# A change to a kernel

A Trainium2 kernel in raw Bass. Each change is traced through the code before it is run; then its result is given, and at the end why.

## The inputs

The reference program's inputs, by name, type and shape:

~~~text
x: float32 [8, 512, 256]
condB_tauraws: float32 [8]
cond_256: float32 [8, 64]
condB_bn2: float32 [8]
cond_1024: float32 [8, 256]
itok_B_0_2: int32 [8]
L0_cond_tau_ctx: float32 []
L0_cond_Wg: float32 [256, 512]
L0_cond_bg: float32 [256]
L0_cond_Wn1: float32 [64, 256]
L0_cond_bn1: float32 [64]
L0_cond_Wsoma: float32 [256, 256]
L0_cond_bsoma: float32 [256]
L0_cond_Wtemp: float32 [256, 256]
L0_cond_btemp: float32 [256]
L0_cond_Wout: float32 [256, 256]
L0_cond_gamma: float32 [256]
L0_cond_beta: float32 [256]
L1_cond_expert_wi: float32 [4, 256, 1024]
L1_cond_expert_wo: float32 [4, 1024, 256]
L1_cond_share_wi: float32 [3, 256, 1024]
L1_cond_share_wo: float32 [3, 1024, 256]
L1_cond_gate_vecs: float32 [3, 4]
L1_cond_gate_w1: float32 [1024, 256]
L1_cond_gate_w2: float32 [256, 4]
~~~

## The kernel

This version passes the check below. Parts that the changes do not touch are left out, as marked.

~~~python
from contextlib import ExitStack
import numpy as np
import concourse.bass as bass
from concourse import mybir
ALU = mybir.AluOpType
ACT = mybir.ActivationFunctionType
F32 = mybir.dt.float32
F32R = mybir.dt.float32r
I32 = mybir.dt.int32
AX_X = mybir.AxisListType.X
P = 128
B, T, E = 8, 512, 256
CT = E // P
D = 8
# ... lines 15 to 28 left out
NU = 4
TT = T // P
LN_EPS = 1e-5
W_N1, W_N2, W_GATE, W_SUM, W_SOMA, W_TEMP, W_OUT, W_ALL = np.cumsum(
    [0, CT * P, P, CT * E, CT * E, CT * E, CT * E, CT * E]).tolist()
W_PARTS = (slice(0, W_GATE), slice(W_GATE, W_SOMA), slice(W_SOMA, W_TEMP), slice(W_TEMP, W_ALL))
# ... lines 35 to 99 left out
HALF = T // 2
# ... lines 101 to 130 left out
def build(nc, x, w_ctx, params, types_row, types_all, shared_wi, shared_wo, expert_wi, expert_wo,
# ... lines 132 to 136 left out
    with ExitStack() as ctx:
        def sb(name, shape, dt=F32):
            return ctx.enter_context(nc.sbuf_tensor(name, shape, dt))
        def sem(name):
            return ctx.enter_context(nc.semaphore(name))
        def sems(name, n):
            return [sem(f"{name}{i}") for i in range(n)]
# ... lines 144 to 150 left out
        wc_hi = sb("wc_hi", [P, W_ALL], F32R)
        wc_lo = sb("wc_lo", [P, W_ALL], F32R)
# ... lines 153 to 162 left out
        alpha = sb("alpha", [P, D + 1])
# ... lines 164 to 181 left out
        normed = sb("normed", [P, TT, E])
# ... lines 183 to 186 left out
        gpart = sb("gpart", [P, E])
        gw2 = sb("gw2", [P, 4, E])
# ... lines 189 to 198 left out
        rstd = sb("rstd", [P, TT])
        eps = sb("eps", [P, 1])
        warmth = sb("warmth", [P, 1])
        ps_up = [ctx.enter_context(nc.psum_tensor(f"ps_up{i}", [P, T], F32)) for i in range(NU)]
        ps_down = [ctx.enter_context(nc.psum_tensor(f"ps_down{i}", [P, T], F32)) for i in range(CT)]
        ps_aux = [ctx.enter_context(nc.psum_tensor(f"ps_aux{i}", [P, T], F32)) for i in range(2)]
# ... lines 205 to 210 stand in the diff
        ones_ready = sem("ones_ready")
        alpha_exp = sem("alpha_exp")
        blend_ready = sem("blend_ready")
        wc_hi_ready = sem("wc_hi_ready")
        wc_ready = sems("wc_ready", len(W_PARTS))
        wi_loaded = sems("wi_loaded", 2)
        wo_loaded = sems("wo_loaded", 2)
        wi_landed = sems("wi_landed", 2)
        wo_landed = sems("wo_landed", 2)
        wi_kept = sems("wi_kept", 2)
        wo_kept = sems("wo_kept", 2)
        ex_loaded = sems("ex_loaded", 2)
        ex_hi_ready = sem("ex_hi_ready")
        ex_lo_ready = sem("ex_lo_ready")
        ex_kept = sems("ex_kept", 2)
# ... lines 226 to 235 left out
        aux_ready = sems("aux_ready", 2)
        aux_free = sems("aux_free", 2)
        x_loaded = sems("x_loaded", 2)
# ... lines 239 to 246 left out
        modb_loaded = sems("modb_loaded", 2)
# ... lines 248 to 279 left out
        last_stored = sems("last_stored", 2)
# ... lines 281 to 284 left out
        final_mixed = sems("final_mixed", 2)
        again_loaded = sems("again_loaded", 2)
# ... lines 287 to 302 left out
        open_modb_loaded = sems("open_modb_loaded", D - TURNED)
# ... lines 304 to 307 left out
        open_weights = sem("open_weights")
# ... lines 309 to 336 left out
        select = gpart[0:D, 0:OPEN_SPREAD * P].rearrange("d (s p) -> d s p", s=OPEN_SPREAD)
        raw_wc = y[:, :, :, :].rearrange("p i c t -> p (i c t)")
# ... lines 339 to 341 left out
        modt = gw2[:, 0, 0:TT * D].rearrange("p (t d) -> p t d", t=TT)
        scaled = [modb[:, i, :, :].rearrange("p d t -> p (d t)").rearrange("p (t e) -> p t e", t=TT) for i in range(2)]
        gpart_hi, gpart_lo = ct_hi[:, 0, 0:E], ct_lo[:, 0, 0:E]
        mod = normed[0:D, 0:T // E, :].rearrange("p t e -> p (t e)")
        open_mod_half = normed[0:D, T // E:2 * T // E, :].rearrange("p t e -> p (t e)")
# ... lines 347 to 354 left out
        turned = temporal[:, :, :].rearrange("p c (t a j) -> p a c t j", t=TT, a=4)
        def x_of(n):
            return xt[n % 2][:, :, :]
        def quarter(i):
            return slice(i * P // 4, (i + 1) * P // 4)
        def raw_part(i):
# ... lines 361 to 366 stand in the diff
            def run(b, parity, p, last, ending=None):
                for k in range(LAST_SLOTS if last else SLOTS):
                    if k == SLOTS:
                        p = ending
                    for s in p.steps(eng, k):
                        beside(s, k, p)
# ... lines 373 to 385 left out
        def slot_of(k, last):
# ... lines 387 to 389 left out
            return k, slice(0, T)
        again_wi = [(xg_hi, xg_lo), (ct_hi[:, :, :], ct_lo[:, :, :])]
        again_wo = [(wc_hi[:, 0:UT * E], wc_lo[:, 0:UT * E]),
# ... lines 393 to 401 left out
        def _(sp):
# ... lines 403 to 466 left out
            def load_x(m):
                if m > 1:
                    sp.wait_ge(x2_ready, (m - 1) * 2)
                sp.dma_start(x_of(m).rearrange("p c t -> p (c t)"), x[m]).then_inc(x_loaded[m % 2], 16)
# ... lines 471 to 494 left out
            def beside(step, k, p):
# ... lines 496 to 501 left out
                elif step.startswith("modb"):
# ... lines 503 to 505 left out
                    if q >= 2:
                        sp.wait_ge(ema_in, (n - 1) * (2 * D) + 4 * (q - 1))
# ... lines 508 to 513 left out
                elif step == "store1":
                    for c in range(CT):
                        sp.wait_ge(final_mixed[1], (NS + 1) * CT + c + 1)
                        sp.dma_start(out[f].rearrange("p (c t) -> p c t", c=CT)[:, c, half(1)], x2[:, p.f_parity, c, half(1)])\
                            .then_inc(last_stored[1], 16)
                elif step == "store":
                    sp.wait_ge(mixed, f * 8 + 8)
# ... lines 521 to 530 stand in the diff
            load_raw_wo(0)
            load_raw_wi(1)
            load_x(1)
            sp.dma_start(raw_part(3), w_ctx[0][:, W_PARTS[3]]).then_inc(wc_loaded[3], 16)
            load_raw_wo(1)
            sp.wait_ge(open_mod_ready, 1)
            sp.dma_start(open_mod_scratch, open_mod_half).then_inc(open_mod_stored, 16)
            sp.wait_ge(open_mod_stored, 16)
            for d in range(TURNED, D):
# ... lines 540 to 552 left out
        def _(pe):
# ... lines 554 to 557 left out
            def up_rest(ps, w_hi, parity, tokens):
                for c in range(CT):
                    mm = pe.matmul(ps, w_hi[c], x2_lo[:, parity, c, tokens], start=False, stop=c == CT - 1)
                return mm
            def up(b, at, parity, tokens=None, done=True, last=False):
# ... lines 563 to 590 left out
                mm = up_rest(ps, [weights(c)[0] for c in range(CT)], parity, tokens)
                if done:
                    mm.then_inc(up_done, 1)
            def down(b, at, last=False):
# ... lines 595 to 604 left out
                for c in range(CT):
# ... lines 606 to 619 left out
                    if SLOTS <= at < AGAIN:
                        bank = ps_aux[1][:, c * HALF:(c + 1) * HALF]
# ... lines 622 to 626 left out
                for bank, w, stop in banks:
                    mm = pe.matmul(bank, w, hid_lo[:, at % NU, tokens], start=False, stop=stop)
                mm.then_inc(down_done, 1)
# ... lines 630 to 637 left out
            def modulation(ps):
                at = slice(W_N2, W_N2 + P)
                pe.matmul(ps, wc_hi[:, at], modh_hi[:, :], start=True, stop=False)
                return pe.matmul(ps, wc_hi[:, at], modh_lo[:, :], start=False, stop=True)
            def project(p, stage, terms):
                for m in range(CT):
                    if later(p.aux[m][stage]):
                        pe.wait_ge(aux_free[m], p.aux[m][stage])
                    for i, (w, xh, xl) in enumerate(terms):
                        at = slice(w + m * P, w + (m + 1) * P)
# ... lines 648 to 655 stand in the diff
            def beside(step, k, p):
                n, f = p.n, p.f
                x_terms = lambda w: [(w + c * E, xg_hi[:, c, :], xg_lo[:, c, :]) for c in range(CT)]
                c_terms = lambda w: [(w + c * E, ct_hi[:, c, :], ct_lo[:, c, :]) for c in range(CT)]
                if step == "soma":
                    project(p, "soma", x_terms(W_SOMA))
                elif step == "mod_hidden":
# ... lines 663 to 665 left out
                    for c in range(CT):
                        at = slice(W_N1 + c * P, W_N1 + (c + 1) * P)
                        mm = product(ps_aux[0][:, :], wc_hi[:, at], wc_lo[:, at], xg_hi[:, c, :], xg_lo[:, c, :],
                                     c == 0, c == CT - 1)
                    mm.then_inc(aux_ready[0], 1)
                elif step == "mod":
                    if n == 1:
                        pe.wait_ge(open_soma1, CT)
                    pe.wait_ge(modh_split, n)
                    if n == 1:
                        pe.wait_ge(wc_ready[0], 1)
                    if later(p.aux[1]["mod"]):
                        pe.wait_ge(aux_free[1], p.aux[1]["mod"])
# ... lines 679 to 684 stand in the diff
                        gate_product(ps_aux[m], m, xh, xl, edge).then_inc(aux_ready[m], 1)
                elif step == "tgate":
                    if n == 1:
                        pe.wait_ge(wc_ready[3], 1)
                    pe.wait_ge(temp_hi_ready, n)
                    at = [[slice(W_TEMP + c * E + m * P, W_TEMP + c * E + (m + 1) * P) for c in range(CT)] for m in range(CT)]
                    for m in range(CT):
                        if later(p.aux[m]["tgate"]):
                            pe.wait_ge(aux_free[m], p.aux[m]["tgate"])
                        for c in range(CT):
                            pe.matmul(ps_aux[m][:, :], wc_hi[:, at[m][c]], ct_hi[:, c, :], start=c == 0, stop=False)
                            pe.matmul(ps_aux[m][:, :], wc_lo[:, at[m][c]], ct_hi[:, c, :], start=False, stop=False)
                    pe.wait_ge(temp_split, n)
                    for m in range(CT):
                        for c in range(CT):
                            mm = pe.matmul(ps_aux[m][:, :], wc_hi[:, at[m][c]], ct_lo[:, c, :], start=False, stop=c == CT - 1)
                        mm.then_inc(aux_ready[m], 1)
                elif step == "out":
                    pe.wait_ge(sg_hi_ready, n)
                    places = [(t, c, slice(t * P, (t + 1) * P), slice(W_OUT + c * E, W_OUT + (c + 1) * E))
                              for t in range(TT) for c in range(CT)]
                    for t, c, tok, at in places:
                        if t % 2 == 0 and c == 0 and later(p.aux[t // 2]["out"]):
                            pe.wait_ge(aux_free[t // 2], p.aux[t // 2]["out"])
                        place = ps_aux[t // 2][:, (t % 2) * E:(t % 2 + 1) * E]
                        pe.matmul(place, xg_hi[:, c, tok], wc_hi[:, at], start=t % 2 == 0 and c == 0, stop=False)
                        pe.matmul(place, xg_hi[:, c, tok], wc_lo[:, at], start=False, stop=False)
                    pe.wait_ge(sg_split, n)
                    for t, c, tok, at in places:
                        mm = pe.matmul(ps_aux[t // 2][:, (t % 2) * E:(t % 2 + 1) * E], xg_lo[:, c, tok], wc_hi[:, at],
                                       start=False, stop=t % 2 == 1 and c == CT - 1)
                        if t % 2 == 1 and c == CT - 1:
                            mm.then_inc(aux_ready[t // 2], 1)
                elif step == "turn":
                    pe.wait_ge(normed_ready, n)
                    for c in range(CT):
                        if later(p.aux[c]["turn"]):
                            pe.wait_ge(aux_free[c], p.aux[c]["turn"])
                        for t in range(TT):
                            mm = pe.transpose(ps_aux[c][:, t * P:(t + 1) * P], normed[:, t, c * P:(c + 1) * P], ident[:, :])
                        mm.then_inc(aux_ready[c], 1)
                elif step == "gate_hidden":
                    if later(p.aux[0]["gate_hidden"]):
                        pe.wait_ge(aux_free[0], p.aux[0]["gate_hidden"])
                    if final(f):
                        pe.wait_ge(gate_part, f * 8 + 8)
                        pe.matmul(ps_aux[0][:, 0:E], ones[:, :], gpart[:, :], start=True, stop=True).then_inc(aux_ready[0], 1)
# ... lines 732 to 743 left out
            def next_x_terms(bank, w, m):
# ... lines 745 to 750 left out
                for c in range(CT):
                    mm = context(bank[:, :], w + c * stride, x1_hi[:, c, :], x1_lo[:, c, :], c == 0, c == CT - 1, m)
# ... lines 753 to 762 left out
            def open_somas(m, tiles=range(CT)):
                for c in tiles:
                    mm = context(ps_down[m][:, :], W_SOMA + c * E, xg_hi[:, c, :], xg_lo[:, c, :], c == 0, c == CT - 1, m)
                if c == CT - 1:
                    mm.then_inc(open_soma, 1)
            def gates_back(c):
                pe.wait_ge(open_pre, CT)
                pe.wait_ge(gated_ready, c + 1)
                for t in range(TT):
                    mm = pe.transpose(ps_aux[t // 2][:, (t % 2) * E + c * P:(t % 2) * E + (c + 1) * P],
                                      gates[:, c, t * P:(t + 1) * P], ident[:, :])
                mm.then_inc(open_gates_back, 1)
            def turn_in(d):
# ... lines 776 to 780 left out
                for t in range(TT):
                    pe.wait_ge(open_scaled, i * TT + t + 1)
                    for c in range(CT):
                        mm = pe.transpose(ps_up[(d + 1) % 2 * CT + c][:, t * P:(t + 1) * P], scaled[i % 2][:, t, c * P:(c + 1) * P],
                                          ident[:, :])
                mm.then_inc(open_turned_in, 1)
            def open_gate(h):
                for c in range(CT):
                    pe.wait_ge(open_total, h * CT + c + 1)
                    for m in range(CT):
                        mm = pe.matmul((ps_aux, ps_up)[h][m][:, half(h)], late_wc[:, c * E + m * P:c * E + (m + 1) * P],
                                       open_total_of[:, c, half(h)], start=c == 0, stop=c == CT - 1)
                        if c == CT - 1:
                            mm.then_inc(open_tgate, 1)
            def open_project(h):
                for c in range(CT):
                    pe.wait_ge(open_sg, h * CT + c + 1)
                    for t in range(2):
                        mm = pe.matmul(ps_up[2 + h][:, t * E:(t + 1) * E], gates[:, c, (2 * h + t) * P:(2 * h + t + 1) * P],
                                       late_wc[:, CT * E + c * E:CT * E + (c + 1) * E], start=c == 0 and t == 0,
                                       stop=c == CT - 1 and t == 1)
                mm.then_inc(open_out, 1)
            def open_turn_back(h):
                bank = (ps_down[0], ps_up[2])[h]
                pe.wait_ge(open_total, 2 * CT)
                for t in range(2):
                    pe.wait_ge(open_normed, 2 * h + t + 1)
                    for c in range(CT):
                        mm = pe.transpose(bank[:, c * HALF + t * P:c * HALF + (t + 1) * P],
                                          normed[:, 2 * h + t, c * P:(c + 1) * P], ident[:, :])
                mm.then_inc(open_turn, 1)
            def opening():
                pe.wait_ge(ones_ready, 1)
                fill("x")
                pe.wait_ge(wc_loaded[0], 16)
                pe.wait_ge(x_loaded[0], 16)
                for c in range(CT):
# ... lines 818 to 826 stand in the diff
                pe.matmul(ps_up[1][:, :], raw_wc[0:H1, W_N2:W_N2 + P], modh[0:H1, :], start=True, stop=True).then_inc(open_mod, 1)
                pe.wait_ge(x_ready, 1)
                pe.wait_ge(wc_ready[1], 1)
                gate_product(ps_aux[1], 1, xg_hi_all, xg_lo_all).then_inc(open_wgate, 1)
                pe.wait_ge(open_select, OPEN_SPREAD)
                pe.wait_ge(mod_ready, 1)
# ... lines 833 to 835 left out
                for t in range(TT):
                    mm = pe.matmul(ps_up[1][:, t * D:(t + 1) * D], mod[:, t * P:(t + 1) * P], ident[0:D, 0:D], start=True,
                                   stop=True)
                mm.then_inc(open_modt_sum, 1)
                pe.wait_ge(wc_ready[2], 1)
# ... lines 841 to 853 left out
                pe.wait_ge(wc_loaded[3], 16)
# ... lines 855 to 858 left out
                next_x_terms(ps_aux[0], W_SOMA, 0).then_inc(open_x1_done, 1)
# ... lines 860 to 867 left out
                next_x_terms(ps_aux[1], W_SOMA, 1).then_inc(open_x1_done, 1)
# ... lines 869 to 873 left out
        def _(act):
            def hi(out_ap, in_ap):
                return act.activation(out_ap, in_ap, ACT.Copy)
            def both(t):
                return t[:, :, :]
            def wi_round(u):
# ... lines 880 to 884 left out
                hi(wi_hi[:, u % 2, :], raw_wi[:, u % 2, :]).then_inc(wi_hi_ready, 1)
            def wo_round(u):
# ... lines 887 to 891 left out
                hi(wo_hi[:, u % 2, :], raw_wo[:, u % 2, :]).then_inc(wo_hi_ready, 1)
            def late_weights_round():
                act.wait_ge(wc_loaded[3], 16)
                hi(wc_hi[:, W_PARTS[3]], late_wc).then_inc(wc_hi_ready, 1)
            def tile_round(j):
                act.wait_ge(ex_loaded[j % 2], 16 * (j // 2 + 1))
                if j == 1:
                    act.wait_ge(wc_ready[3], 1)
                hi(ex[:, j % 2, 0, :].bitcast(F32R), ex[:, j % 2, 1, :]).then_inc(ex_hi_ready, 1)
# ... lines 901 to 933 left out
            def beside(step, k, p):
                n, f = p.n, p.f
                if step == "next_x_hi":
                    act.wait_ge(x_loaded[(n + 1) % 2], ((n + 1) // 2 + 1) * 16)
                    hi(both(xg_hi), both(x_of(n + 1))).then_inc(x_hi_ready, 1)
# ... lines 939 to 943 left out
                elif step == "mod_hidden":
                    act.wait_ge(aux_ready[0], p.aux[0]["mod_hidden"] + 1)
                    act.activation(modh[:, :], ps_aux[0][:, :], ACT.Gelu, bias=col(C_BN1)).then_inc(aux_free[0], 1)
                    act.wait_ge(aux_free[0], p.aux[0]["mod_hidden"] + 1)
                    hi(modh_hi[:, :], modh[:, :]).then_inc(modh_hi_ready, 1)
# ... lines 949 to 963 left out
                elif step == "temp_hi":
                    act.wait_ge(ema_sum, (n - 1) * (2 * D) + 2 * D)
                    hi(both(ct_hi), both(temporal)).then_inc(temp_hi_ready, 1)
                elif step == "sg_hi":
                    act.wait_ge(sg_ready, (n - 1) * 2 + 2)
                    hi(both(xg_hi), both(gates)).then_inc(sg_hi_ready, 1)
# ... lines 970 to 979 left out
                elif step == "base":
                    act.wait_ge(gated_ready, n * CT + CT)
                    for c in range(CT):
                        act.activation(x_of(n)[:, c, :], x_of(n)[:, c, :], ACT.Identity, bias=col(C_BETA, c)).then_inc(base_ready, 1)
# ... lines 984 to 986 left out
                elif step == "x2_hi":
                    act.wait_ge(x2_ready, n * 2 + 2)
                    hi(both(x2_hi[:, p.n_parity, :, :]), both(x2[:, p.n_parity, :, :])).then_inc(x2_hi_ready, 1)
                elif step == "gate_part_hi":
                    act.wait_ge(gate_part, f * 8 + 8)
                    hi(gpart_hi, gpart[:, :]).then_inc(gate_part_hi_ready, 1)
# ... lines 993 to 999 left out
            def opening():
                act.wait_ge(par_loaded, 16)
                act.activation(alpha[:, :], par[:, C_TAU:C_TAU + D + 1], ACT.Exp).then_inc(alpha_exp, 1)
                act.wait_ge(consts_ready, 1)
                for c in range(CT):
                    act.activation(blend_w[:, c, :], par[:, C_BLEND + c * D:C_BLEND + (c + 1) * D], ACT.Exp,
                                   bias=soft[:, c:c + 1], accum_out=soft[:, 2 + c:3 + c]).then_inc(alpha_exp, 1)
                for t in range(TYPES):
                    act.activation(pairs[:, t, :], par[:, C_GV + t * NE:C_GV + (t + 1) * NE], ACT.Exp,
                                   bias=soft[:, 4 + t:5 + t], scale=10.0, accum_out=soft[:, 7 + t:8 + t])\
                        .then_inc(alpha_exp, 1)
                fetch_table(ACT.Gelu)
                act.wait_ge(x_loaded[0], 16)
                hi(both(xg_hi), both(x_of(0))).then_inc(x_hi_ready, 1)
# ... lines 1014 to 1021 stand in the diff
                fetch_table(ACT.Sigmoid)
                act.wait_ge(wc_loaded[2], 16)
                hi(wc_hi[:, W_PARTS[2]], raw_wc[:, W_PARTS[2]]).then_inc(wc_hi_ready, 1)
                def diagonals(d):
                    for c in range(CT):
                        at = d * CT + c
# ... lines 1028 to 1032 left out
                act.activation(mod[:, :], ps_up[1][0:D, :], ACT.Sigmoid, bias=par[0:D, C_BN2:C_BN2 + 1]).then_inc(mod_ready, 1)
# ... lines 1034 to 1044 left out
                def next_x_round():
                    act.wait_ge(x_loaded[1], 16)
                    hi(both(x1_hi), both(x_of(1))).then_inc(open_x1_hi, 1)
                def scale_gates(d):
# ... lines 1049 to 1053 left out
                    for t in range(TT):
                        act.activation(scaled[i % 2][:, t, :], ps_aux[t // 2][:, (t % 2) * E:(t % 2 + 1) * E], ACT.Copy,
# ... lines 1056 to 1074 left out
                def base(c):
                    act.activation(x2[:, 0, c, :], x_of(0)[:, c, :], ACT.Identity, bias=col(C_BETA, c)).then_inc(open_base, 1)
# ... lines 1077 to 1085 left out
                def x2_round(h):
                    for c in range(CT):
                        act.wait_ge((open_resid, x2_ready)[c], h + 1)
                        hi(x2_hi[:, 0, c, half(h)], x2[:, 0, c, half(h)]).then_inc(open_x2_hi, 1)
# ... lines 1090 to 1104 left out
                hi(modh_hi[:, :], modh[:, :]).then_inc(modh_hi_ready, 1)
                for c in range(CT):
                    act.wait_ge(open_x1_done, (1, 3)[c])
                    act.activation(soma[:, c, :], ps_aux[c][:, :], ACT.Gelu, bias=col(C_BSOMA, c)).then_inc(open_soma1, 1)
# ... lines 1109 to 1113 left out
        def _(dve):
            def lo(out_ap, in_ap, hi_ap):
                return dve.tensor_tensor(out_ap, in_ap, f32(hi_ap), ALU.subtract)
# ... lines 1117 to 1123 left out
            def wi_rest(u):
                dve.wait_ge(wi_hi_ready, u + 1)
                lo(wi_lo[:, u % 2, :], raw_wi[:, u % 2, :], wi_hi[:, u % 2, :]).then_inc(wi_ready, 1)
            def wo_rest(u):
                dve.wait_ge(wo_hi_ready, u + 1)
                lo(wo_lo[:, u % 2, :], raw_wo[:, u % 2, :], wo_hi[:, u % 2, :]).then_inc(wo_ready, 1)
            def tile_rest(j):
                dve.wait_ge(ex_hi_ready, j + 1)
                lo(ex[:, j % 2, 1, :].bitcast(F32R), ex[:, j % 2, 1, :], ex[:, j % 2, 0, :]).then_inc(ex_lo_ready, 1)
            def add_expert_b(b, tokens, done, tiles=range(CT)):
                dve.wait_ge(down_done, b * SLOTS + SLOTS)
                dve.wait_ge(y_ready, b * 8 + 8)
                for c in tiles:
                    dve.scalar_tensor_tensor(y[:, 0, c, tokens], ps_down[c][:, tokens], wa_now[:, 1:2], y[:, 0, c, tokens],
                                             ALU.mult, ALU.add).then_inc(done, 1)
# ... lines 1139 to 1169 left out
            def mix(f, parity, i):
# ... lines 1171 to 1173 left out
                for c in range(CT):
                    if at:
                        dve.wait_ge(mixed, f * 8 + (2 * at - 1 + c))
                    dve.scalar_tensor_tensor(x2[:, parity, c, :], y[:, y_at(i, parity), c, :], g[:, i:i + 1], x2[:, parity, c, :],
                                             ALU.mult, ALU.add).then_inc(mixed, 1)
            def final_add(h, at, parity, part, scale, tiles=range(CT)):
                for c in tiles:
                    if at:
                        dve.wait_ge(final_mixed[h], 2 * at - 1 + c)
                    dve.scalar_tensor_tensor(x2[:, parity, c, half(h)], part(c), scale, x2[:, parity, c, half(h)],
                                             ALU.mult, ALU.add).then_inc(final_mixed[h], 1)
            def final_part(step, parity):
                if step == "final_scale":
                    dve.wait_ge(gate_soft, (B - 1) * 6 + 6)
                    dve.tensor_scalar(final_w[:, :], wa_now[:, :], g[:, 0:1], None, ALU.mult).then_inc(final_scale, 1)
# ... lines 1189 to 1208 left out
            def ema_scan(n, d, c):
                dve.wait_ge(ema_in, (n - 1) * (2 * D) + (2 * d + 1 + c))
# ... lines 1211 to 1213 left out
            def beside(step, k, p):
                n, f = p.n, p.f
                if step == "next_x_lo":
                    dve.wait_ge(x_hi_ready, n + 1)
                    lo(both(xg_lo), both(x_of(n + 1)), both(xg_hi)).then_inc(x_ready, 1)
                elif step == "wgate_scan":
                    for c in range(CT):
                        dve.wait_ge(aux_ready[c], p.aux[c]["wgate"] + 1)
                        gate_scan(c).then_inc(aux_free[c], 1)
                        if n == 1 and c == 0:
                            dve.wait_ge(wc_hi_ready, 5)
                            lo(wc_lo[:, W_PARTS[3]], late_wc, wc_hi[:, W_PARTS[3]]).then_inc(wc_ready[3], 1)
                elif step == "mod_hidden_lo":
                    dve.wait_ge(modh_hi_ready, n)
                    lo(modh_lo[:, :], modh[:, :], modh_hi[:, :]).then_inc(modh_split, 1)
                elif step == "gated":
                    for c in range(CT):
                        dve.wait_ge(wgate_ready, (n - 1) * 2 + c + 1)
                        dve.tensor_tensor(gates[:, c, :], gates[:, c, :], x_of(n)[:, c, :], ALU.mult).then_inc(gated_ready, 1)
                elif step.startswith("ema_in"):
# ... lines 1234 to 1238 left out
                    for c in range(CT):
                        if d:
                            dve.wait_ge(ema_sum, (n - 1) * (2 * D) + (2 * d - 1 + c))
                        dve.scalar_tensor_tensor(trace_of(d)[:, c, :], modb[:, d // 2 % 2, d % 2, :], blend_w[:, c, d:d + 1],
                                                 gates[:, c, :], ALU.mult, ALU.mult).then_inc(ema_in, 1)
                    ema_scan(n, d, 0)
                elif step.startswith("ema_out"):
                    d = int(step[-1])
                    ema_scan(n, d, 1)
                    if d:
                        for c in range(CT):
                            dve.wait_ge(ema_trace, (n - 1) * (2 * D - 2) + (2 * d - 1 + c))
                            dve.tensor_tensor(temporal[:, c, :], trace[:, c, :], temporal[:, c, :], ALU.add).then_inc(ema_sum, 1)
                elif step == "temp_lo":
                    dve.wait_ge(temp_hi_ready, n)
                    lo(both(ct_lo), both(temporal), both(ct_hi)).then_inc(temp_split, 1)
                elif step == "sg":
                    for c in range(CT):
                        dve.wait_ge(aux_free[c], p.aux[c]["tgate"] + 1)
                        dve.tensor_tensor(gates[:, c, :], gates[:, c, :], soma[:, c, :], ALU.mult).then_inc(sg_ready, 1)
                elif step == "sg_lo":
                    dve.wait_ge(sg_hi_ready, n)
                    lo(both(xg_lo), both(gates), both(xg_hi)).then_inc(sg_split, 1)
                elif step == "ln_stats":
                    for t in range(TT):
                        dve.wait_ge(aux_ready[t // 2], p.aux[t // 2]["out"] + 1)
                        dve.bn_stats(stats[:, t, :], ps_aux[t // 2][:, (t % 2) * E:(t % 2 + 1) * E]).then_inc(stats_ready, 1)
# ... lines 1266 to 1288 left out
                elif step == "residual":
# ... lines 1290 to 1292 left out
                    for c in range(CT):
                        dve.scalar_tensor_tensor(x2[:, p.n_parity, c, :], temporal[:, c, :], col(C_GAMMA, c), x_of(n)[:, c, :],
                                                 ALU.mult, ALU.add).then_inc(x2_ready, 1)
# ... lines 1296 to 1304 left out
                elif step == "gate_part":
# ... lines 1306 to 1308 left out
                    for i, q in ((6, 0), (7, 1)):
                        dve.wait_ge(gate_part, f * 8 + i)
                        dve.scalar_tensor_tensor(gpart[:, :], gw1[:, q, :], y[:, 0, q, 0:1], gpart[:, :], ALU.mult,
                                                 ALU.add).then_inc(gate_part, 1)
                elif step == "gate_part_lo":
                    dve.wait_ge(gate_part, f * 8 + 8)
                    dve.wait_ge(gate_part_hi_ready, f + 1)
                    lo(gpart_lo, gpart[:, :], gpart_hi).then_inc(gate_part_split, 1)
# ... lines 1317 to 1326 left out
                elif step == "gate_soft":
                    dve.wait_ge(gate_sig, f + 1)
                    dve.tensor_scalar(gexp[:, :], gsig[:, :], -1.0, 1.0, ALU.mult, ALU.add).then_inc(gate_soft, 1)
# ... lines 1330 to 1332 left out
                    dve.tensor_tensor(gexp[:, :], gexp[:, :], gsig[:, :], ALU.mult).then_inc(gate_soft, 1)
                    dve.wait_ge(gate_soft, f * 6 + 3)
                    dve.tensor_reduce(gsum[:, :], gexp[:, :], AX_X, ALU.add).then_inc(gate_soft, 1)
# ... lines 1336 to 1338 left out
                    dve.tensor_scalar(g[:, :], gexp[:, :], grec[:, :], None, ALU.mult).then_inc(gate_soft, 1)
# ... lines 1340 to 1397 left out
            def open_gated(c):
                dve.wait_ge(open_wsig, c + 1)
                dve.tensor_tensor(gates[:, c, :], gates[:, c, :], x_of(0)[:, c, :], ALU.mult).then_inc(gated_ready, 1)
            def open_input(d, c):
# ... lines 1402 to 1404 left out
                dve.scalar_tensor_tensor(open_traces[d % len(open_traces)][:, c, :], modulation, 0.5, gates[:, c, :],
                                         ALU.add, ALU.mult).then_inc(open_in_dve, 1)
            def open_scan(d, c, tokens=slice(0, T)):
# ... lines 1408 to 1421 left out
                dve.tensor_tensor_scan(buf[:, c, tokens], alpha[:, d:d + 1].broadcast_to([P, tokens.stop - tokens.start]), into,
                                       first, ALU.mult, ALU.add).then_inc(open_trace, 1)
            def open_total_end(h, c):
# ... lines 1425 to 1428 left out
                dve.scalar_tensor_tensor(open_total_of[:, c, half(h)], open_traces[d % len(open_traces)][:, c, half(h)],
                                         blend_w[:, c, d:d + 1], ps_down[c][:, half(h)], ALU.mult, ALU.add)\
                    .then_inc(open_total, 1)
            def open_somatic(h, c):
                dve.wait_ge(open_tsig, h * CT + c + 1)
                dve.tensor_tensor(gates[:, c, half(h)], gates[:, c, half(h)], soma[:, c, half(h)], ALU.mult).then_inc(open_sg, 1)
            def open_norm_in(h):
                dve.wait_ge(open_out, h + 1)
                for t in range(2):
                    dve.bn_stats(stats[:, 2 * h + t, :], ps_up[2 + h][:, t * E:(t + 1) * E]).then_inc(open_stats, 1)
# ... lines 1439 to 1442 left out
            def open_norm_out(h, between=None):
# ... lines 1444 to 1447 left out
                for t in range(2):
# ... lines 1449 to 1451 left out
                    dve.tensor_scalar(normed[:, at, :], ps_up[2 + h][:, t * E:(t + 1) * E], meanvar[:, at, 0:1],
                                      rstd[:, at:at + 1], ALU.subtract, ALU.mult).then_inc(open_normed, 1)
            def open_residual(h):
                dve.wait_ge(open_turn, h + 1)
                for c in range(CT):
                    dve.wait_ge(open_base, c + 1)
                    dve.scalar_tensor_tensor(x2[:, 0, c, half(h)], (ps_down[0], ps_up[2])[h][:, c * HALF:(c + 1) * HALF],
                                             col(C_GAMMA, c), x2[:, 0, c, half(h)], ALU.mult, ALU.add)\
                        .then_inc((open_resid, x2_ready)[c], 1)
            def open_x2_lo(h):
                dve.wait_ge(open_x2_hi, (h + 1) * CT)
                return lo(x2_lo[:, 0, :, half(h)], x2[:, 0, :, half(h)], x2_hi[:, 0, :, half(h)])
# ... lines 1464 to 1482 stand in the diff
                        .then_inc(open_select, 1)
                dve.wait_ge(open_wgate, 1)
                gate_scan(0).then_inc(open_pre, 1)
                dve.wait_ge(wc_hi_ready, 4)
                lo(wc_lo[:, W_PARTS[2]], raw_wc[:, W_PARTS[2]], wc_hi[:, W_PARTS[2]]).then_inc(wc_ready[2], 1)
                open_gated(0)
                lo(wc_lo[:, 0:W_N2], raw_wc[:, 0:W_N2], wc_hi[:, 0:W_N2])
                at = slice(W_N2, W_N2 + P)
                lo(wc_hi[H1:P, at], raw_wc[H1:P, at], wc_hi[H1:P, at]).then_inc(wc_ready[0], 1)
                dve.wait_ge(open_wgate, 2)
                gate_scan(1).then_inc(open_pre, 1)
                open_input(0, 0)
                open_gated(1)
# ... lines 1496 to 1501 stand in the diff
                open_scan(D - 1, 0, half(0))
                open_scan(D - 1, 1, half(0))
                for c in range(CT):
                    open_total_end(0, c)
                for c in range(CT):
                    open_scan(D - 1, c, half(1))
# ... lines 1508 to 1512 left out
                lo(x1_lo, x_of(1), x1_hi).then_inc(open_x1_split, 1)
# ... lines 1514 to 1528 left out
            lo(modh_lo[:, :], modh[:, :], modh_hi[:, :]).then_inc(modh_split, 1)
# ... lines 1530 to 1536 left out
        def _(pool):
# ... lines 1538 to 1553 left out
            for d in range(TURNED, D):
                pool.wait_ge(open_modb_loaded[d - TURNED], 16)
                for c in range(CT):
                    pool.wait_ge(gated_ready, c + 1)
                    pool.tensor_tensor(open_traces[d][:, c, :], open_modb[d - TURNED], gates[:, c, :], ALU.mult)\
# ... lines 1559 to 1568 left out
def kernel(**inputs):
    import concourse.bacc as bacc
    from concourse.bass_utils import run_bass_kernel_spmd
    a = {k: np.asarray(v) for k, v in inputs.items()}
    def rows(w):
        k, n = w.shape[0] // P, w.shape[1]
        return w.reshape(k, P, n).transpose(1, 0, 2).reshape(P, k * n)
    def cols(v):
        return v.reshape(-1, P).T
    def padded(w, r, c):
        out = np.zeros((r, c), np.float32)
        out[:w.shape[0], :w.shape[1]] = w
        return out
# ... lines 1582 to 1588 stand in the diff
        cols(a["L0_cond_beta"]), np.tile(a["L0_cond_bn1"][:, None], (2, 1)), padded(a["condB_bn2"][:, None], P, 1),
        a["cond_1024"].reshape(D, CT, P).transpose(2, 1, 0).reshape(P, CT * D),
        every(np.concatenate([a["condB_tauraws"], a["L0_cond_tau_ctx"].reshape(1)])),
        every(a["L1_cond_gate_vecs"])], axis=1)
    def wi_units(w):
        return w.reshape(-1, CT, P, 2, UF).transpose(0, 3, 2, 1, 4).reshape(-1, 2, P, CT * UF)
    def wo_units(w):
        return w.reshape(-1, 2, UT, P, E).transpose(0, 1, 3, 2, 4).reshape(-1, 2, P, UT * E)
    sent = {
        "x": a["x"].reshape(B, T, CT, P).transpose(0, 3, 2, 1).reshape(B, P, CT * T),
        "w_ctx": np.stack([w_ctx, padded(np.eye(P, dtype=np.float32), P, w_ctx.shape[1])]),
        "params": params,
        "types_row": a["itok_B_0_2"].reshape(1, B),
# ... lines 1602 to 1606 left out
        "gate_w1": rows(a["L1_cond_gate_w1"]),
# ... lines 1608 to 1611 left out
    for name, v in sent.items():
        v = np.ascontiguousarray(v)
# ... lines 1614 to 1618 left out
    got = np.asarray(r.results[0]["out_t"])
    return np.ascontiguousarray(got.reshape(B, P, CT, T).transpose(0, 3, 2, 1).reshape(B, T, E))
~~~

## The check

Each version is built for the chip and then run in the instruction-level simulator with its race detector on. The run must end, and the outputs must be finite and agree with the reference within bounds. A version can fail by a data race, a semaphore race, a deadlock, NaN or inf, wrong values, a read of memory that it has not written, or a refusal by the build. The simulator fills memory that was never written with NaN and refuses most reads of bytes that still belong to an earlier tile. The race detector takes semaphore waits and drains, with what follows from them, as order. Queue order serves between TensorE's matmuls and transposes, except in the row-tile case below; on another engine it does not order a compute instruction's write after an earlier compute instruction's read, whatever the distance. It also counts as data races, when nothing orders them, two engines on one PSUM bank and 32-partition quadrant, reads included; two matmuls from different row tiles of one tiling mode into one bank and quadrant; and two Pool instructions in which different Q7 cores both read or both write the same 16 partitions, the cores being counted from each operand's start partition. A wait on an engine's compute instruction covers its earlier compute instructions. Most reads of SBUF or PSUM bytes last written under another tensor's name are refused, padding included.

## Change 1, to the kernel above

~~~diff
--- before.py
+++ after.py
@@ -205,6 +205,7 @@
         par_loaded = sem("par_loaded")
         types_loaded = sem("types_loaded")
         wc_loaded = sems("wc_loaded", len(W_PARTS))
+        gate_loaded = sems("gate_loaded", 2)
         ident_loaded = sem("ident_loaded")
         consts_ready = sem("consts_ready")
         consts_chain = sem("consts_chain")
@@ -361,6 +362,11 @@
             return late_wc if i == 3 else raw_wc[:, W_PARTS[i]]
         def half(h):
             return slice(h * HALF, (h + 1) * HALF)
+        def gate_half(m):
+            return slice(W_GATE + m * CT * E, W_GATE + (m + 1) * CT * E)
+        def gate_block(of_sum, c, m):
+            start = W_GATE + ((m * 2 + of_sum) * CT + c) * P
+            return slice(start, start + P)
         def col(c, i=0):
             return par[:, c + i:c + i + 1]
         def drive(eng, mixture, beside):
@@ -521,10 +527,11 @@
                     sp.dma_start(out[f], x2[:, p.f_parity, :, :].rearrange("p c t -> p (c t)")).then_inc(out_stored, 16)
             sp.dma_start(par[:, :], params).then_inc(par_loaded, 16)
             load_x(0)
-            for i in range(3):
-                sp.dma_start(raw_part(i), w_ctx[0][:, W_PARTS[i]]).then_inc(wc_loaded[i], 16)
+            for at, loaded in ((W_PARTS[0], wc_loaded[0]), (gate_half(0), gate_loaded[0]), (gate_half(1), gate_loaded[1]),
+                               (W_PARTS[2], wc_loaded[2])):
+                sp.dma_start(raw_wc[:, at], w_ctx[0][:, at]).then_inc(loaded, 16)
             sp.dma_start(ident[:, :], w_ctx[1][:, 0:P]).then_inc(ident_loaded, 16)
-            sp.wait_ge(wc_loaded[1], 16)
+            sp.wait_ge(gate_loaded[1], 16)
             load_raw_wi(0)
             sp.dma_start(types_sb[:, :], types_row).then_inc(types_loaded, 16)
             sp.dma_start(types_b[:, :], types_all).then_inc(types_loaded, 16)
@@ -648,8 +655,8 @@
                         mm = product(ps_aux[m][:, :], wc_hi[:, at], wc_lo[:, at], xh, xl, i == 0, i == len(terms) - 1)
                     mm.then_inc(aux_ready[m], 1)
             def gate_product(ps, m, xh, xl, edge=EDGE):
-                for i, (w, c, back) in enumerate(((W_SUM, 0, 0), (W_GATE, 0, 1), (W_GATE, 1, 1), (W_SUM, 1, 0))):
-                    at = slice(w + c * E + m * P, w + c * E + (m + 1) * P)
+                for i, (c, back) in enumerate(((0, 0), (0, 1), (1, 1), (1, 0))):
+                    at = gate_block(1 - back, c, m)
                     tokens = slice(edge - back, edge - back + T)
                     mm = product(ps[:, :], wc_hi[:, at], wc_lo[:, at], xh[:, c, tokens], xl[:, c, tokens], i == 0, i == 3)
                 return mm
@@ -679,6 +686,8 @@
                     modulation(ps_aux[1][:, :]).then_inc(aux_ready[1], 1)
                 elif step == "wgate":
                     xh, xl, edge = (xg_hi_all, xg_lo_all, EDGE) if n > 1 else (x1_hi_all, x1_lo_all, EDGE1)
+                    if n == 1:
+                        pe.wait_ge(wc_ready[1], 2)
                     for m in range(CT):
                         if later(p.aux[m]["wgate"]):
                             pe.wait_ge(aux_free[m], p.aux[m]["wgate"])
@@ -818,9 +827,9 @@
                     mm = pe.matmul(ps_up[0][:, :], raw_wc[:, W_N1 + c * P:W_N1 + (c + 1) * P], x_of(0)[:, c, :], start=c == 0,
                                    stop=c == CT - 1)
                 mm.then_inc(open_hidden, 1)
-                for i, (w, c, back) in enumerate(((W_SUM, 0, 0), (W_GATE, 0, 1), (W_GATE, 1, 1), (W_SUM, 1, 0))):
+                for i, (c, back) in enumerate(((0, 0), (0, 1), (1, 1), (1, 0))):
                     pe.wait_ge(open_weights, 1 + back)
-                    mm = pe.matmul(ps_aux[0][:, back:T], raw_wc[:, w + c * E:w + c * E + P], x_of(0)[:, c, 0:T - back],
+                    mm = pe.matmul(ps_aux[0][:, back:T], raw_wc[:, gate_block(1 - back, c, 0)], x_of(0)[:, c, 0:T - back],
                                    start=i == 0, stop=i == 3)
                 mm.then_inc(open_wgate, 1)
                 pe.wait_ge(open_modh, 1)
@@ -1014,8 +1023,8 @@
                 act.wait_ge(open_hidden, 1)
                 act.activation(modh[:, :], ps_up[0][:, :], ACT.Gelu, bias=col(C_BN1)).then_inc(open_modh, 1)
                 act.wait_ge(open_weights, 2 * CT)
-                for at in (slice(W_SUM, W_SOMA), slice(W_GATE, W_SUM)):
-                    hi(wc_hi[:, at], raw_wc[:, at]).then_inc(wc_hi_ready, 1)
+                for m in (1, 0):
+                    hi(wc_hi[:, gate_half(m)], raw_wc[:, gate_half(m)]).then_inc(wc_hi_ready, 1)
                 act.wait_ge(wc_loaded[0], 16)
                 hi(wc_hi[:, W_PARTS[0]], raw_wc[:, W_PARTS[0]]).then_inc(wc_hi_ready, 1)
                 act.wait_ge(warm, 1)
@@ -1464,19 +1473,21 @@
             def opening():
                 maxima_and_decays()
                 blend_weights()
-                dve.wait_ge(wc_loaded[1], 16)
-                to_x, to_ctx = slice(W_GATE, W_SUM), slice(W_SUM, W_SOMA)
-                for m in range(CT):
-                    of_x, of_ctx = (raw_wc[:, at].rearrange("p (c e) -> p c e", c=CT)[:, :, m * P:(m + 1) * P]
-                                    for at in (to_x, to_ctx))
-                    dve.tensor_tensor(of_ctx, of_x, of_ctx, ALU.add).then_inc(open_weights, 1)
-                    dve.tensor_scalar(of_x, of_x, alpha[:, D:D + 1], -1.0, ALU.mult, ALU.mult).then_inc(open_weights, 1)
+                def gate_weights(m):
+                    dve.wait_ge(gate_loaded[m], 16)
+                    of_x, of_ctx = (slice(gate_block(s, 0, m).start, gate_block(s, CT - 1, m).stop) for s in range(2))
+                    dve.tensor_tensor(raw_wc[:, of_ctx], raw_wc[:, of_x], raw_wc[:, of_ctx], ALU.add).then_inc(open_weights, 1)
+                    dve.tensor_scalar(raw_wc[:, of_x], raw_wc[:, of_x], alpha[:, D:D + 1], -1.0, ALU.mult, ALU.mult)\
+                        .then_inc(open_weights, 1)
+                def gate_rest(m):
+                    at = gate_half(m)
+                    dve.wait_ge(wc_hi_ready, 2 - m)
+                    lo(wc_lo[:, at], raw_wc[:, at], wc_hi[:, at]).then_inc(wc_ready[1], 1)
+                gate_weights(0)
                 dve.wait_ge(x_hi_ready, 1)
                 lo(both(xg_lo), both(x_of(0)), both(xg_hi)).then_inc(x_ready, 1)
-                for i, at in enumerate((to_ctx, to_x)):
-                    dve.wait_ge(wc_hi_ready, 1 + i)
-                    last = lo(wc_lo[:, at], raw_wc[:, at], wc_hi[:, at])
-                last.then_inc(wc_ready[1], 1)
+                gate_weights(1)
+                gate_rest(1)
                 dve.wait_ge(ident_loaded, 16)
                 for d in range(OPEN_SPREAD):
                     dve.tensor_scalar(select[:, d, :], ones[0:D, :], ident[0:D, d:d + 1], None, ALU.mult)\
@@ -1496,6 +1507,7 @@
                 open_scan(0, 0)
                 open_input(0, 1)
                 open_scan(0, 1)
+                gate_rest(0)
                 for d in range(1, D - 1):
                     for c in range(CT):
                         open_scan(d, c)
@@ -1582,7 +1594,7 @@
     def every(v):
         return np.tile(v.reshape(1, -1), (P, 1))
     w_ctx = np.concatenate([
-        rows(np.tile(a["L0_cond_Wn1"].T, (1, 2))), padded(np.tile(a["cond_256"].T, (2, 1)), P, P), rows(a["L0_cond_Wg"].T),
+        rows(np.tile(a["L0_cond_Wn1"].T, (1, 2))), padded(np.tile(a["cond_256"].T, (2, 1)), P, P), rows(a["L0_cond_Wg"].T).reshape(P, 2, CT, CT, P).transpose(0, 3, 1, 2, 4).reshape(P, 4 * E),
         rows(a["L0_cond_Wsoma"].T), rows(a["L0_cond_Wtemp"].T), rows(a["L0_cond_Wout"].T)], axis=1)
     params = np.concatenate([
         cols(a["L0_cond_bg"]), cols(a["L0_cond_bsoma"]), cols(a["L0_cond_btemp"]), cols(a["L0_cond_gamma"]),
~~~

### Trace

1. The hunks, in order.
   - Semaphores: adds `gate_loaded` (2).
   - Helpers: adds `gate_half(m)` and `gate_block(of_sum, c, m)`, column slices of `raw_wc`, `wc_hi` and `wc_lo`.
   - SP: three weight loads become four; the pacing wait moves from `wc_loaded[1]` to `gate_loaded[1]`.
   - PE `gate_product`: new column index.
   - PE `wgate`: new wait `wc_ready[1] >= 2` for n = 1.
   - PE `opening`: raw gate product into `ps_aux[0]` with the new index.
   - ACT `opening`: rounds the gate by m, order 1 then 0.
   - DVE `opening`: `gate_weights(m)`, `gate_rest(m)`; `wc_ready[1]` now increments twice.
   - DVE: `gate_rest(0)` placed after `open_scan(0, 1)`.
   - Host: permutes the gate columns of `w_ctx`.

2. Layout. Cumulative widths 256, 128, then 512 each give W_N2 = 256, W_GATE = 384, W_SUM = 896, W_SOMA = 1408, W_TEMP = 1920, W_ALL = 2944. `gate_half(0)` is 384:896 and `gate_half(1)` is 896:1408, together exactly `W_PARTS[1]`. `gate_block(0,0,0)` starts at 384, `(0,1,0)` at 512, `(1,0,0)` at 640, `(1,1,0)` at 768. For m = 1 the starts are 896, 1024, 1152, 1280. Each block is 128 wide, with no overlap.

3. Does the host array have the same order? `rows(Wg.T)` has four row groups of 256 columns, group = s*2 + c and column = m*128 + j, as the old offsets `w + c * E + m * P` read it. `reshape(P, 2, CT, CT, P)` names these (p, s, c, m, j). `transpose(0, 3, 1, 2, 4)` gives (p, m, s, c, j), so the flat column is ((m*2+s)*2+c)*128 + j. That is `gate_block(s, c, m)` minus W_GATE. The width stays 1024, and `w_ctx` stays 2944 wide.

4. SP loads. The four slices are 0:384, 384:896, 896:1408 and 1408:1920. Each increments its own semaphore by 16, and the Trainium skill's DMA page says the full 16 means the data landed. `wc_loaded[1]` no longer increments. Every printed wait on it (SP pacing, DVE opening) is replaced in the diff. A wait in an unseen line cannot be excluded by sight, but the printed waits name indices 0, 2 and 3 only.

5. `gate_weights(m)`. For m = 0, `of_x` is 384:640 and `of_ctx` is 640:896; for m = 1, 896:1152 and 1152:1408. The `tensor_tensor` writes `of_ctx = of_x + of_ctx`, then the `tensor_scalar` writes `of_x = -alpha*of_x`. The wait on `gate_loaded[m]` is on the half both operands lie in. All operands are SBUF fp32 starting at partition 0, so the two-quadrant hazard does not arise.
   The second instruction writes `of_x`, which the first reads, with no wait between. By the check's wording, could that be counted? The removed loop had the same two instructions on the same engine, adjacent, with the same read and the same in-place write, and that version is known to pass the very detector. The diff changes the access from two runs of 128 to one run of 256 and leaves the relation as it was. This gives no new pair.

6. Does PE's raw product read finished blocks? Its sequence is (c, back) = (0,0), (0,1), (1,1), (1,0). The first waits `open_weights >= 1` and reads `gate_block(1, 0, 0)` = 640:768, written by increment 1. The second waits 2 and reads `gate_block(0, 0, 0)` = 384:512, written by increment 2. The third reads 512:640, also increment 2. The fourth reads 768:896, increment 1. All lie in m = 0, and `gate_weights(0)` comes first. Signs match: back 0 uses the sum, back 1 uses -alpha times the x weights, as before.

7. ACT. `act.wait_ge(open_weights, 2 * CT)` is 4, so both halves are finished. `for m in (1, 0)` yields `wc_hi_ready` 1 for half 1 and 2 for half 0; part 0 is 3, part 2 is 4, the late part 5. The other waits, `wc_hi_ready, 4` and `5`, keep their meaning.

8. `gate_rest(m)` waits `2 - m`: `gate_rest(1)` waits 1, `gate_rest(0)` waits 2. Both match step 7. Each `lo` reads `raw_wc`, written by DVE itself; the wait chain through ACT's `open_weights >= 4` covers that read after write. `wc_lo` is F32R, and its gate columns are written by `lo`, as before.

9. PE's split gate product in the opening: `wait_ge(wc_ready[1], 1)` then `gate_product(ps_aux[1], 1, …)`. It reads half 1 of `wc_hi` and `wc_lo`. The first increment of `wc_ready[1]` is `gate_rest(1)`, exactly that half, and it covers ACT's write through DVE's wait. The second increment comes later on the same engine, so no other increment can meet the wait first.

10. m = 0 in the split form is first read at step `wgate`, n = 1. The new `wait_ge(wc_ready[1], 2)` stands before the m loop, and only `gate_rest(0)` supplies the second increment. Later n come after it on PE. `open_somas` and the printed `next_x_terms` calls use W_SOMA, outside 384:1408. `context`'s unseen lines are not needed for these columns.

11. Is there a cycle? DVE: `gate_weights(0)`, the x remainder (needs ACT's x rounding, which waits on x), `gate_weights(1)` (DMA), then `gate_rest(1)`, which waits for ACT. ACT waits `open_hidden`, which PE gives after `wc_loaded[0]` and x, and `open_weights` 4, already given. PE then waits `open_modh`, given by ACT before its weights wait, `x_ready` and `wc_ready[1]`. DVE reaches `gate_rest(0)` after waiting `wc_hi_ready >= 4`, so its wait on 2 is met at once. It closes without a cycle.

12. Lifetime. `raw_wc` is a view of `y`, and `gate_rest(0)` now reads 384:896 later, after `open_scan(0, 1)`. Who could overwrite those bytes by then? Candidates are `open_traces`, `open_modb` and `x1_hi`, whose definitions are left out. Pool writes `open_traces[d]` after `gated_ready >= c + 1`. The printed `lo` of 0:W_N2 and of W_N2 also read columns 0:384 of `y` after `open_gated(0)`. Pool's first c = 0 trace over the first 512 columns would therefore already have raced in the passing version, which argues against that trace lying there. Columns 512:896 are not settled by that argument. The printed lines show no writer of `y` in the opening.

13. `wc_lo` half 0 is written later than before. It held weights from an earlier point in the passing version up to `wgate` n = 1, so no other live data can lie there in that interval.

14. Weighing. Layout, counts, waits and host permutation agree. The riskiest new access is the late read of `raw_wc[:, 384:896]` in `gate_rest(0)`; its data side closes by `wait_ge(wc_hi_ready, 2 - m)` and its consumer by `pe.wait_ge(wc_ready[1], 2)`. The remaining risk is an unseen alias of `y`, which would show as a data race or, if its write is ordered before the read, as wrong values. The forecast is a pass.

Verdict before the run: it passes the check (chance of passing: 73 in 100).

### Result

The version passed the check. It also gave the right result on a Trainium2 chip.

## Why change 1 passed

A near version failed with a semaphore race:

~~~text
SemaphoreRace: DVE (I-8379) waits for semaphore $103 wc_loaded1 >= 16, which can be met by SP (I-55) (incremented it to 16) and also by SP (I-56) (incremented it to 32): on hardware the wait may pass after either.
~~~

From that version to this one:

~~~diff
--- before.py
+++ after.py
@@ -206,4 +206,5 @@
         types_loaded = sem("types_loaded")
         wc_loaded = sems("wc_loaded", len(W_PARTS))
+        gate_loaded = sems("gate_loaded", 2)
         ident_loaded = sem("ident_loaded")
         consts_ready = sem("consts_ready")
@@ -527,8 +528,9 @@
             sp.dma_start(par[:, :], params).then_inc(par_loaded, 16)
             load_x(0)
-            for i, at in ((0, W_PARTS[0]), (1, gate_half(0)), (1, gate_half(1)), (2, W_PARTS[2])):
-                sp.dma_start(raw_wc[:, at], w_ctx[0][:, at]).then_inc(wc_loaded[i], 16)
+            for at, loaded in ((W_PARTS[0], wc_loaded[0]), (gate_half(0), gate_loaded[0]), (gate_half(1), gate_loaded[1]),
+                               (W_PARTS[2], wc_loaded[2])):
+                sp.dma_start(raw_wc[:, at], w_ctx[0][:, at]).then_inc(loaded, 16)
             sp.dma_start(ident[:, :], w_ctx[1][:, 0:P]).then_inc(ident_loaded, 16)
-            sp.wait_ge(wc_loaded[1], 32)
+            sp.wait_ge(gate_loaded[1], 16)
             load_raw_wi(0)
             sp.dma_start(types_sb[:, :], types_row).then_inc(types_loaded, 16)
@@ -1473,5 +1475,5 @@
                 blend_weights()
                 def gate_weights(m):
-                    dve.wait_ge(wc_loaded[1], 16 * (m + 1))
+                    dve.wait_ge(gate_loaded[m], 16)
                     of_x, of_ctx = (slice(gate_block(s, 0, m).start, gate_block(s, CT - 1, m).stop) for s in range(2))
                     dve.tensor_tensor(raw_wc[:, of_ctx], raw_wc[:, of_x], raw_wc[:, of_ctx], ALU.add).then_inc(open_weights, 1)
~~~

The place where it could most easily have broken is the gate load, now two DMAs in flight together. Each half has its own semaphore: `(gate_half(0), gate_loaded[0]), (gate_half(1), gate_loaded[1])`, and DVE waits `dve.wait_ge(gate_loaded[m], 16)`. Only one DMA increments each, so 16 can only mean that this half has landed.

The near version put both DMAs on `wc_loaded[1]` and waited `16 * (m + 1)`. For m = 0 that is 16, the wait in the message: `waits for semaphore $103 wc_loaded1 >= 16`, which SP (I-55) or SP (I-56) can meet. The message's 16 and 32 are one order of completion. The rule is in the message and in the Trainium skill's DMA page: two DMAs in flight on one semaphore can fill a count with early engine completions before the first has fully landed, so each in-flight slot that is awaited separately needs its own. On a chip the near version could then read half 0 of `raw_wc` stale (not run).

The consumers hold too. `gate_rest(1)` gives the first increment of `wc_ready[1]`, before the opening's product with m = 1. `gate_rest(0)` gives the second, which `pe.wait_ge(wc_ready[1], 2)` awaits before PE reads half 0 of `wc_hi` and `wc_lo`.

The trace in hindsight. The forecast was right. Step 4 decided it: one semaphore per half, 16 each. Steps 8 to 10 close the consumers.

Step 12 is false in "The printed lines show no writer of `y` in the opening": `raw_wc` is its view, and the SP weight loads and `gate_weights` write it there. For columns 384:896 those writes come before `gate_rest(0)` by `gate_loaded` and `open_weights`. The step's doubt about an unseen alias of `y` rested on left-out lines; the simulator's pass settles it for the detector. Step 4's doubt about unseen waits on `wc_loaded[1]` is settled likewise, since such a wait would never be met. Step 5 leaned on the earlier version's pass for the in-place write; this pass settles that for the detector.

To carry over. When one DMA load is split so that its consumer can start on the first part, check that each part in flight that is awaited separately has its own semaphore, and that each later reader waits for the count that covers its own part.
